# A change to a kernel

A Trainium2 kernel in raw Bass. Each change is traced through the code before it is run; then its result is given, and at the end why.

## The inputs

From the reference program:

~~~python
kernel_name = 'mk_prb_d1_jaxref_r4_178fbd'
_drawn_inputs = setup_inputs
def setup_inputs(seed: int=0):
    np.random.seed(seed)
    _w = jnp.asarray
    def _L0_attn_setup():
        import jax, jax.numpy as jnp
        import numpy as np
        B, T, DM = (4, 512, 256)
        H, DK, DV = (16, 64, 64)
        key = jax.random.key(seed)
        ks = jax.random.split(key, 6)
        s = 0.02
        x = jax.random.normal(ks[0], (B, T, DM), dtype=jnp.float32)
        Wq = jax.random.normal(ks[1], (H, DM, DK), dtype=jnp.float32) * s
        Wk = jax.random.normal(ks[2], (H, DM, DK), dtype=jnp.float32) * s
        Wv = jax.random.normal(ks[3], (H, DM, DV), dtype=jnp.float32) * s
        Wo = jax.random.normal(ks[4], (H * DV, DM), dtype=jnp.float32) * s
        bo = jnp.zeros((DM,), dtype=jnp.float32)
        return {'x': x, 'Wq': Wq, 'Wk': Wk, 'Wv': Wv, 'Wo': Wo, 'bo': bo}
    _L0_attn_in = _L0_attn_setup()
    def _L0_ffn_setup():
        import jax, jax.numpy as jnp
        import numpy as np
        B, S, D = (2, 512, 256)
        I = 128
        E = 16
        TOP_K = 2
        def _mlp(x, wg, wu, wd):
            return jnp.einsum('bsi,id->bsd', jax.nn.silu(x @ wg) * (x @ wu), wd)
        key = jax.random.key(seed)
        ks = jax.random.split(key, 10)
        sc_d = 1.0 / np.sqrt(D)
        sc_i = 1.0 / np.sqrt(I)
        return {'x': jax.random.normal(ks[0], (B, S, D), dtype=jnp.float32), 'gate_w': jax.random.normal(ks[1], (D, E), dtype=jnp.float32) * sc_d, 'gate_b': jnp.zeros((E,), dtype=jnp.float32), 'shared_wg': jax.random.normal(ks[2], (D, I), dtype=jnp.float32) * sc_d, 'shared_wu': jax.random.normal(ks[3], (D, I), dtype=jnp.float32) * sc_d, 'shared_wd': jax.random.normal(ks[4], (I, D), dtype=jnp.float32) * sc_i, 'experts_wg': jax.random.normal(ks[5], (E, D, I), dtype=jnp.float32) * sc_d, 'experts_wu': jax.random.normal(ks[6], (E, D, I), dtype=jnp.float32) * sc_d, 'experts_wd': jax.random.normal(ks[7], (E, I, D), dtype=jnp.float32) * sc_i}
    _L0_ffn_in = _L0_ffn_setup()
    _d = {'L0_attn_x': _L0_attn_in['x'], 'L0_attn_Wq': _L0_attn_in['Wq'], 'L0_attn_Wk': _L0_attn_in['Wk'], 'L0_attn_Wv': _L0_attn_in['Wv'], 'L0_attn_Wo': _L0_attn_in['Wo'], 'L0_attn_bo': _L0_attn_in['bo'], 'L0_ffn_gate_w': _L0_ffn_in['gate_w'], 'L0_ffn_gate_b': _L0_ffn_in['gate_b'], 'L0_ffn_shared_wg': _L0_ffn_in['shared_wg'], 'L0_ffn_shared_wu': _L0_ffn_in['shared_wu'], 'L0_ffn_shared_wd': _L0_ffn_in['shared_wd'], 'L0_ffn_experts_wg': _L0_ffn_in['experts_wg'], 'L0_ffn_experts_wu': _L0_ffn_in['experts_wu'], 'L0_ffn_experts_wd': _L0_ffn_in['experts_wd']}
    _x0 = _d['L0_attn_x']
    _d['L0_attn_x'] = jax.random.normal(jax.random.fold_in(jax.random.key(seed), 1), (16, 512, 256), dtype=_x0.dtype)
    del _x0
    return _d
def setup_inputs(seed=0):
    import zlib
    import numpy as np
    out = dict(_drawn_inputs(seed))
    spreads = {'L0_attn_bo': (0.0, 0.379), 'L0_ffn_gate_b': (0.0, 0.1)}
    factors = {'L0_attn_Wq': 8.0, 'L0_attn_Wk': 8.0, 'L0_attn_Wv': 5.061, 'L0_attn_Wo': 5.084}
    for name, (base, spread) in spreads.items():
        noise = np.random.default_rng([zlib.crc32(name.encode()), seed]).standard_normal(out[name].shape)
        drawn = base * np.exp(spread * noise) if base else spread * noise
        out[name] = jnp.asarray(drawn.astype(out[name].dtype))
    for name, factor in factors.items():
        out[name] = (out[name] * factor).astype(out[name].dtype)
    return out
~~~

## The kernel

This version passes the check below. Parts that the changes do not touch are left out, as marked.

~~~python
from contextlib import ExitStack
import numpy as np
import concourse.bass as bass
from concourse import mybir
F32 = mybir.dt.float32
F32R = mybir.dt.float32r
BF16 = mybir.dt.bfloat16
I32 = mybir.dt.int32
ALU = mybir.AluOpType
ACT = mybir.ActivationFunctionType
AX = mybir.AxisListType
P = 128
B, T, D = 16, 512, 256
H, DK = 16, 64
E, FF = 16, 128
KD = D // P
QT = T // P
NTOK = B * T
TT = NTOK // P
PAIRS = H // 2
HALVES = 2
HI, LO = 0, 1
SCALE = DK ** -0.5
EPS = 1e-5
MASKED = 1e30
# ... lines 26 to 29 left out
WPART = KD * FF
# ... lines 31 to 38 left out
DOWN_COLS = slice(2 * WPART, 3 * WPART)
# ... lines 40 to 43 left out
def stage_a(nc, ins, dram, keep):
    begun = keep["begun"]
    with ExitStack() as ctx:
        def sb(name, shape, dt=F32):
            return ctx.enter_context(nc.sbuf_tensor("a_" + name, shape, dt))
        def pb(name, shape, dt=F32):
# ... lines 50 to 52 left out
        ident = keep["ident"]
# ... lines 54 to 78 left out
        before = sb("before", [P, P], BF16)
# ... lines 80 to 90 left out
        row = sb("row", [P, 1])
# ... lines 92 to 134 left out
        def stage_view(n):
            return staged[:, n * H * DK:(n + 1) * H * DK].rearrange("p (h d) -> p h d", h=H)
        loads = []
        for src, which in ((wq_src, 0), (wk_src, 1)):
# ... lines 139 to 144 left out
        loads.append((wo_src, staged[:, 6 * H * DK:6 * H * DK + PAIRS * D].rearrange("p (j n) -> p j n", j=PAIRS),
                      [wo[:, hl, :, :] for hl in range(2)]))
        with nc.Block() as block:
            @block.sync
            def _(sp):
# ... lines 150 to 168 left out
                for src, view, _ in loads:
                    sp.dma_start(view, src).then_inc(stage_loaded, DMA)
                for n, name in enumerate(("wg", "wu", "wd")):
                    src = ins["L0_ffn_shared_" + name]
                    to = shared_in[:, n * WPART:(n + 1) * WPART]
                    if n < 2:
                        to, src = to.rearrange("p (k f) -> p k f", k=KD), src.rearrange("(k p) f -> p k f", p=P)
                    sp.dma_start(to, src).then_inc(stage_loaded, DMA)
# ... lines 177 to 185 left out
            def _(pool):
# ... lines 187 to 195 left out
                pool.memset(ident[:, :], 0.0).then_inc(made, 1)
                pool.memset(keep["mask"][:, :], 0.0).then_inc(made, 1)
                pool.wait_ge(made, 7)
                pool.affine_select(out=before[:, :], in_=before[:, :], compare_op=ALU.is_gt, fill=0.0, base=0,
                                   pattern=[[1, P]], channel_multiplier=-1).then_inc(made, 1)
                pool.affine_select(out=ident[:, :], in_=ident[:, :], compare_op=ALU.not_equal, fill=1.0, base=0,
                                   pattern=[[-1, P]], channel_multiplier=1).then_inc(made, 1)
                pool.affine_select(out=keep["mask"][:, T - P:T], in_=keep["mask"][:, T - P:T], compare_op=ALU.is_ge,
                                   fill=MASKED, base=0, pattern=[[-1, P]], channel_multiplier=1).then_inc(made, 1)
# ... lines 205 to 207 left out
                for n, (_, view, parts) in enumerate(loads):
# ... lines 209 to 215 left out
            def _(act):
# ... lines 217 to 223 left out
                act.activation(keep["ident_r"][:, :], ident[:, :], ACT.Copy)
                act.activation(gate_w_split[:, HI, :, :], gate_w[:, :, :], ACT.Copy).then_inc(gw_hi, 1)
# ... lines 226 to 228 left out
                def split_xt(b, g, r):
                    act.wait_ge(xnt_stored[r], START + g * DMA)
                    for k in range(KD):
                        act.wait_ge(xt_ready, START + b * KD + k + 1)
                        act.activation(xnt[r][:, HI, k, :], xt_ps[r][:, k, :], ACT.Copy).then_inc(hi_done, 1)
# ... lines 234 to 254 left out
                queries = staged[:, 0:KD * H * DK]
                act.activation(queries, queries, ACT.Copy, scale=-SCALE).then_inc(scaled, 1)
                act.wait_ge(scaled, 1)
                for _, view, parts in loads:
                    src = view if len(parts[HI].shape) == 3 else view.rearrange("p (j h) d -> p j h d", h=2)
                    act.activation(parts[HI], src, ACT.Copy).then_inc(stage_hi, 1)
                act.activation(shared[:, HI, :], shared_in[:, :], ACT.Copy).then_inc(shared_hi, 1)
                act.wait_ge(zero_stored, ZERO_PARTS * DMA)
            @block.vector
            def _(dve):
# ... lines 265 to 267 left out
                def moments(b, loads, r):
                    dve.wait_ge(x_loaded[r], loads * DMA)
                    for q in range(QT):
                        last = dve.bn_stats(stats[r][:, q, :], x_in[r][:, q, :])
                    last.then_inc(step, 1)
                    wait_apart(dve, step, b + 1, begun)
                    for q in range(QT):
                        last = dve.bn_aggr(mean_var[r][:, q, :], stats[r][:, q, :])
                    last.then_inc(mean_done, 1)
                def normalise(b, loads, r, free):
# ... lines 278 to 283 left out
                    for q in range(QT):
                        last = dve.tensor_scalar(xn[r][:, q, :], x_in[r][:, q, :], mean_var[r][:, q, 0:1],
                                                 rstd[r][:, q:q + 1], ALU.subtract, ALU.mult)
                    last.then_inc(xn_done, 1)
# ... lines 288 to 338 left out
                half = TT // 2
                for n in range(2):
                    then(dve.tensor_copy(tile_sum[:, n * half:(n + 1) * half, :],
# ... lines 342 to 354 left out
                for n in range(2):
                    part = spots[:, n * half:(n + 1) * half, :]
# ... lines 357 to 368 left out
            def _(pe):
                pe.wait_ge(made, MADE)
                pe.wait_ge(gw_split, 1)
                with pe.Fori(0, B // 2) as g:
                    for r in range(2):
# ... lines 374 to 376 left out
                        for k in range(KD):
                            for q in range(QT):
                                last = pe.transpose(xt_ps[r][:, k, q * P:(q + 1) * P], xn[r][:, q, k * P:(k + 1) * P],
                                                    ident[:, :])
                            last.then_inc(xt_ready, 1)
# ... lines 382 to 384 left out
                        for k in range(KD):
                            for wa, xb in PASSES:
                                n += 1
                                last = pe.matmul(lg_ps[r][:, :], gate_w_split[:, wa, k, :], xnt[r][:, xb, k, :],
                                                 start=(n == 1), stop=(n == KD * len(PASSES)))
                        last.then_inc(lg_ready, 1)
                        wait_apart(pe, lt_out, START + g * 2, begun)
                        wait_apart(pe, lg_out, START + b + 1, begun)
                        for q in range(QT):
                            last = pe.transpose(lt_ps[r][:, q, 0:E], logits_t[r][:, q * P:(q + 1) * P], ident[0:E, 0:E])
                        last.then_inc(lt_ready, 1)
                pe.wait_ge(both_ready, 1)
                flat = both[:, :, :].rearrange("p t e -> p (t e)")
                for n in range(2):
                    pe.matmul(xt_ps[0][:, n, :], before[:, :], flat[:, n * T:(n + 1) * T], start=True, stop=True)
                    last = pe.matmul(xt_ps[1][:, n, :], ones_b[:, :], flat[:, n * T:(n + 1) * T], start=True, stop=True)
                last.then_inc(rank_ready, 1)
MADE = 13
def stage_b(nc, ins, dram, keep):
    begun = keep["begun"]
    with ExitStack() as ctx:
        def sb(name, shape, dt=F32):
            return ctx.enter_context(nc.sbuf_tensor("b_" + name, shape, dt))
        def pb(name, shape, dt=F32):
# ... lines 409 to 412 left out
        ident, w = keep["ident"], keep["shared"]
# ... lines 414 to 446 left out
        def round_of(g, r, ahead):
            return g + (r + ahead) // DEEP
        with nc.Block() as block:
            @block.sync
            def _(sp):
# ... lines 452 to 457 left out
                def pack(expert):
                    for n, name in enumerate(("wg", "wu", "wd")):
                        to = dram["experts"][bass.ds(expert, 2), :, n * WPART:(n + 1) * WPART]
                        src = ins["L0_ffn_experts_" + name][bass.ds(expert, 2), :, :]
                        for k in range(KD if n < 2 else 1):
                            part = (to[:, :, k * FF:(k + 1) * FF], src[:, k * P:(k + 1) * P, :]) if n < 2 else (to, src)
# ... lines 464 to 488 left out
            def _(pool):
# ... lines 490 to 505 left out
            def _(pe):
                def transposes(b, g, r):
                    pe.wait_ge(rows_loaded[r], (g + 1) * DMA)
                    pe.wait_ge(xt_done, START + b * KD)
                    for k in range(KD):
                        for q in range(QT):
                            last = pe.transpose(xt_ps[:, k, q * P:(q + 1) * P], rows[r][:, q, k * P:(k + 1) * P],
                                                ident[:, :])
                        last.then_inc(xt_ready, 1)
                def step(b, g, r, there):
                    pe.wait_ge(xt_done, START + (b + 1) * KD)
                    pe.wait_ge(hidden_done, START + b)
                    for to, cols in ((gate_ps[r % 2], gate_cols), (up_ps[r % 2], up_cols)):
                        n = 0
                        for k in range(KD):
                            for wa, xb in PASSES:
                                n += 1
                                last = pe.matmul(to[:, :], w[:, wa, cols(k)], xt[r % 2][:, xb, k, :], start=(n == 1),
                                                 stop=(n == KD * len(PASSES)))
                    last.then_inc(gu_ready, 1)
# ... lines 526 to 529 left out
                    for q in range(QT):
                        for n, (ha, wb) in enumerate(PASSES):
                            last = pe.matmul(y_ps[:, q, :], hs[r % 2][:, ha, q * P:(q + 1) * P], w[:, wb, DOWN_COLS],
                                             start=(n == 0), stop=(n == len(PASSES) - 1))
                    last.then_inc(y_ready, 1)
# ... lines 535 to 537 left out
            def _(act):
                def split_xt(b, r):
                    for k in range(KD):
                        act.wait_ge(xt_ready, b * KD + k + 1)
                        act.activation(xt[r % 2][:, HI, k, :], xt_ps[:, k, :], ACT.Copy).then_inc(xt_hi, 1)
                def step(b, g, r, there):
# ... lines 544 to 549 left out
                    act.activation(hs[r % 2][:, HI, :], hidden[r % 2][:, :], ACT.Copy).then_inc(hs_hi, 1)
# ... lines 551 to 553 left out
            def _(dve):
# ... lines 555 to 593 left out
def stage_c(nc, dram, keep):
    begun = keep["begun"]
    with ExitStack() as ctx:
        def sb(name, shape, dt=F32):
            return ctx.enter_context(nc.sbuf_tensor("c_" + name, shape, dt))
        def pb(name, shape, dt=F32):
# ... lines 600 to 604 left out
        ident = keep["ident_r"]
        row = [sb(f"row{r}", [P, 1], I32) for r in range(DEEP)]
# ... lines 607 to 636 left out
        def round_of(g, r, ahead):
            return g + (r + ahead) // DEEP
        with nc.Block() as block:
            @block.sync
            def _(sp):
# ... lines 642 to 659 left out
            def _(pool):
# ... lines 661 to 690 left out
            def _(pe):
                def tick(t, g, r, there):
                    if there(2):
# ... lines 694 to 697 left out
                        for k in range(KD):
                            for s in range(SUB):
                                last = pe.transpose(xt_ps[r % 2][:, k, s * P:(s + 1) * P].bitcast(F32R), x[h][:, s, k * P:(k + 1) * P],
                                                    ident[:, :])
                        last.then_inc(xt_ready, 1)
                    if there(1):
# ... lines 704 to 708 left out
                        for part, cols in enumerate((gate_cols, up_cols)):
                            n = 0
                            for k in range(KD):
                                for wa, xb in PASSES:
                                    n += 1
                                    last = pe.matmul(gu_ps[o][:, part, :], w[h][:, wa, cols(k)], xt[o][:, xb, k, :],
                                                     start=(n == 1), stop=(n == KD * len(PASSES)))
                        last.then_inc(gu_ready, 1)
                    if there(0):
# ... lines 718 to 720 left out
                        for s in range(SUB):
                            for n, (ha, wb) in enumerate(PASSES):
                                last = pe.matmul(y_ps[r % 2][:, s, :], hs[r % 2][:, ha, s * P:(s + 1) * P],
                                                 w[r][:, wb, DOWN_COLS], start=(n == 0), stop=(n == len(PASSES) - 1))
                        last.then_inc(y_ready, 1)
# ... lines 726 to 728 left out
            def _(act):
                def split_weights(g, r):
                    act.wait_ge(w_loaded[r], (g + 1) * DMA)
                    act.activation(w[r][:, HI, :], w_in[r][:, :], ACT.Copy).then_inc(w_hi, 1)
                def take_y(t, g, r):
                    act.wait_ge(y_ready, START + t + 1)
                    act.wait_ge(y_stored[r], START + g * DMA)
                    act.activation(y[r][:, :, :], y_ps[r % 2][:, :, :], ACT.Copy).then_inc(y_done, 1)
                def tick(t, g, r, there):
                    if there(2):
# ... lines 739 to 741 left out
                        act.activation(xt[r % 2][:, HI, :, :], xt_ps[r % 2][:, :, :], ACT.Copy).then_inc(xt_hi, 1)
# ... lines 743 to 751 left out
                    if there(1):
# ... lines 753 to 755 left out
                        act.activation(hs[o][:, HI, :], hidden[o][:, :], ACT.Copy).then_inc(hs_hi, 1)
# ... lines 757 to 760 left out
            def _(dve):
                def look_up(t, r):
                    dve.tensor_copy(row[r][:, :], keep["weight_row"][:, bass.ds(t, 1)]).then_inc(row_done, 1)
                def tick(t, g, r, there):
                    if there(0) and there(FETCH):
                        dve.wait_ge(w_loaded[(r + 2) % DEEP], (round_of(g, r, 2) + 1) * DMA)
                        look_up(t + FETCH, (r + FETCH) % DEEP)
                    if there(2):
                        dve.wait_ge(xt_hi, t + 3)
                        dve.tensor_tensor(xt[r % 2][:, LO, :, :], xt_ps[r % 2][:, :, :],
                                          xt[r % 2][:, HI, :, :].bitcast(F32), ALU.subtract).then_inc(xt_done, 1)
                    if there(1):
                        o = (r + 1) % 2
                        dve.wait_ge(tanh_done, t + 2)
                        dve.scalar_tensor_tensor(gated[o][:, :], tanh[o][:, :], 1.0, gu_ps[o][:, 0, :], ALU.add, ALU.mult
                                                 ).then_inc(gated_done, 1)
                        dve.wait_ge(gated_done, t + 2)
                        dve.scalar_tensor_tensor(hidden[o][:, :], gated[o][:, :], 0.5, gu_ps[o][:, 1, :], ALU.mult,
                                                 ALU.mult).then_inc(hidden_done, 1)
                    if there(0) and there(3):
                        split_down(t + 3, (r + 3) % DEEP)
                    if there(1):
                        dve.wait_ge(hs_hi, t + 2)
                        dve.tensor_tensor(hs[o][:, LO, :], hidden[o][:, :], hs[o][:, HI, :].bitcast(F32),
                                          ALU.subtract).then_inc(hs_done, 1)
                def split_down(t, r):
                    dve.wait_ge(w_hi, t + 1)
                    dve.tensor_tensor(w[r][:, LO, DOWN_COLS], w_in[r][:, DOWN_COLS], w[r][:, HI, DOWN_COLS].bitcast(F32),
                                      ALU.subtract).then_inc(down_split, 1)
                for t in range(FETCH):
                    if t >= DEEP:
                        dve.wait_ge(w_loaded[t % DEEP], DMA)
                    look_up(t, t % DEEP)
                for t in range(3):
                    split_down(t, t)
                ticks(dve, 2, tick)
def stage_d(nc, dram, keep, out):
    begun = keep["begun"]
    with ExitStack() as ctx:
        def sb(name, shape, dt=F32):
            return ctx.enter_context(nc.sbuf_tensor("d_" + name, shape, dt))
        def sem(name):
            return ctx.enter_context(nc.semaphore("d_" + name))
        ident, mask = keep["ident_r"], keep["mask"]
        wqk, wv, wo = keep["wqk"], keep["wv"], keep["wo"]
        xnt = [sb(f"xnt{r}", [P, HALVES, KD, T], F32R) for r in range(2)]
        ks = [[sb(f"ks{r}{hl}", [P, T], F32R) for hl in range(HALVES)] for r in range(2)]
        qs = [[sb(f"qs{r}{hl}", [P, T], F32R) for hl in range(HALVES)] for r in range(2)]
        v = [sb(f"v{r}", [P, QT, 2 * P]) for r in range(2)]
        probs_at = nc.sbuf_base
        probs = sb("probs", [P, QT, 2, T])
        moved = nc.alloc_sbuf_tensor_at("d_probs_moved", [P, QT, 2, T], F32R, offset=probs_at)
        probs_t = {3: sb("probs_t3", [P, 2, 4, P]), 1: sb("probs_t1", [P, 2, 2, P]), 20: sb("probs_t20", [P, 2, 4, P])}
        out_t = [[sb(f"out_t{r}{hl}", [P, PAIRS // 2, T], F32R) for hl in range(HALVES)] for r in range(2)]
        bias = sb("bias", [P, QT, 2])
        total = {31: sb("total31", [P, 4]), 20: sb("total20", [P, 4])}
        inverse = {31: sb("inverse31", [P, 4]), 20: sb("inverse20", [P, 4])}
        base = [sb(f"base{r}", [P, QT, D]) for r in range(2)]
        half_sum = sb("half_sum", [P, QT, D])
        summed = sb("summed", [P, QT, D])
        routed = sb("routed", [P, 2, QT, D])
        ring = [ctx.enter_context(nc.psum_tensor(f"d_bank{n}", [P, T], F32)) for n in range(8)]
        xnt_loaded = [sem(f"xnt_loaded{r}") for r in range(2)]
        base_loaded = [sem(f"base_loaded{r}") for r in range(2)]
        stored = sem("stored")
        p_ready, p_hi, p_out = sem("p_ready"), sem("p_hi"), sem("p_out")
        v_ready = sem("v_ready")
        v_out = [sem(f"v_out{r}") for r in range(2)]
        s_ready, s_out = sem("s_ready"), sem("s_out")
        exp_done, inverse_done, norm_done = sem("exp_done"), sem("inverse_done"), sem("norm_done")
        t_ready = sem("t_ready")
        t_out = [sem(f"t_out{r}") for r in range(2)]
        w_ready, w_hi, w_out = sem("w_ready"), sem("w_hi"), sem("w_out")
        o_ready, o_out = sem("o_ready"), sem("o_out")
        gathered = [sem(f"gathered{q}") for q in range(QT)]
        weighted, first_added, routed_added = sem("weighted"), sem("first_added"), sem("routed_added")
        out_d = out.rearrange("b (q p) d -> b p q d", p=P)
        UNITS = B * PAIRS
        STEPS = range(-2, UNITS + 4)
        GROUP = PAIRS // 2
# ... lines 841 to 847 stand in the diff
            if kind[0] == "s":
                return 0 <= u + 1 < UNITS
            if kind in "kqv":
                return u + 2 < UNITS
            return 4 <= u if kind == "o" else 0 <= u < UNITS
        def emptied(kind, r, u):
            if kind[0] == "t":
                return t_out[r], 3 * u + FILL[int(kind[1:])] + 1
            if kind[0] == "s":
                last = {"s3": 3, "s1": 1, "s20": 0}[kind]
                return s_out, 8 * (u + 1) + NTH[last, r] + 1
            if kind in "kq":
                return p_out, 2 * (u + 2) + "kq".index(kind) + 1
            if kind == "v":
                return v_out[u % 2], (u + 2) // 2 + 1
            return (o_out, u - 3) if kind == "o" else (w_out, u + 1)
        banks, held = {}, [None] * 8
        for u in STEPS:
            for n, kind in enumerate(ORDER):
                at = ((u + 2) * len(ORDER) + n) % 8
                if there(kind, u):
                    r = n % 2 if kind[0] in "st" else 0
                    banks[kind, r, u] = at, held[at] and emptied(*held[at])
                    held[at] = kind, r, u
        def bank(kind, u, r=0):
            return ring[banks[kind, r, u][0]]
        with nc.Block() as block:
            @block.sync
            def _(sp):
                def load_xnt(b):
                    for k in range(KD):
                        sp.dma_start(xnt[b % 2][:, :, k, :].bitcast(F32), dram["xnt"][b].rearrange(
                            "p (a k t) -> p a k t", a=HALVES, k=KD)[:, :, k, :]).then_inc(xnt_loaded[b % 2], DMA)
                def load_base(b):
                    sp.dma_start(base[b % 2][:, :, :], dram["base"][b]).then_inc(base_loaded[b % 2], DMA)
                for b in range(2):
                    load_xnt(b)
                    load_base(b)
                for b in range(B):
                    if b + 2 < B:
                        sp.wait_ge(p_ready, 2 * PAIRS * (b + 1))
                        sp.wait_ge(v_ready, PAIRS * (b + 1))
                        load_xnt(b + 2)
                        sp.wait_ge(o_out, b * PAIRS + GROUP)
                        load_base(b + 2)
                    sp.wait_ge(o_out, (b + 1) * PAIRS)
                    sp.dma_start(out_d[b], summed[:, :, :]).then_inc(stored, DMA)
                sp.wait_ge(stored, B * DMA)
            @block.tensor
            def _(pe):
                def take(kind, u, r=0):
                    at, free = banks[kind, r, u]
                    if free is not None:
                        pe.wait_ge(*free)
                    return ring[at]
                def project(kind, u):
                    to, n = take(kind, u), u + 2
                    pe.wait_ge(xnt_loaded[n // PAIRS % 2], (n // PAIRS // 2 + 1) * KD * DMA)
                    first = True
                    for k in range(KD):
                        for wa, xb in PASSES:
                            last = pe.matmul(to[:, :], wqk[:, n % PAIRS, "qk".index(kind), wa, k, :],
                                             xnt[n // PAIRS % 2][:, xb, k, :], start=first,
                                             stop=(k == KD - 1 and (wa, xb) == PASSES[-1]))
                            first = False
                    last.then_inc(p_ready, 1)
                def project_v(u):
                    to, n = take("v", u), (u + 2) // 2
                    b, cols = n // 4, slice(n % 4 * 2 * P, (n % 4 + 1) * 2 * P)
                    for t in range(2):
                        tok = u % 2 * 2 + t
                        for k in range(KD):
                            for xa, wb in PASSES:
                                last = pe.matmul(to[:, t * 2 * P:(t + 1) * 2 * P], xnt[b % 2][:, xa, k, tok * P:(tok + 1) * P],
                                                 wv[:, wb, k, cols], start=(k == 0 and (xa, wb) == PASSES[0]),
# ... lines 923 to 938 stand in the diff
                    pe.wait_ge(p_out, 2 * (u + 1) + 2)
                    for i, at in PARTS[fill]:
                        cols = (i + 1) * P
                        for n, (qa, kb) in enumerate(PASSES):
                            for h in range(2):
                                last = pe.matmul(to[h][:, at * P:at * P + cols], qs[r][qa][half(h), i * P:(i + 1) * P],
                                                 ks[r][kb][half(h), 0:cols], start=(n == 0), stop=(n == len(PASSES) - 1))
                    last.then_inc(s_ready, 1)
                def weigh(u):
                    to = take("w", u)
                    for r in range(2):
                        pe.wait_ge(t_out[r], 3 * u + 3)
                        pe.wait_ge(v_out[r], u // 2 + 1)
                    for fill, parts in PARTS.items():
                        for i, at in parts:
                            for j in range(i + 1):
                                for h in range(2):
                                    col = u % 2 * P + h * DK
                                    last = pe.matmul(to[half(h), i * P:(i + 1) * P], v[u // 2 % 2][:, j, col:col + DK],
                                                     probs_t[fill][:, h, at + j, :], start=(j == 0), stop=(j == i))
                    last.then_inc(w_ready, 1)
                def project_out(u):
                    to, g, q = take("o", u), (u - 4) // GROUP, (u - 4) % GROUP
                    pe.wait_ge(w_out, (g + 1) * GROUP)
                    for j in range(GROUP):
                        for n, (oa, wb) in enumerate(PASSES):
                            last = pe.matmul(to[:, 0:D], out_t[g % 2][oa][:, j, q * P:(q + 1) * P],
                                             wo[:, wb, g % 2 * GROUP + j, :], start=(j == 0 and n == 0),
                                             stop=(j == GROUP - 1 and n == len(PASSES) - 1))
# ... lines 968 to 986 stand in the diff
                        project_out(u)
                    if attends:
                        weigh(u)
            @block.scalar
            def _(act):
# ... lines 992 to 999 stand in the diff
                    part = probs[:, i, h, 0:(i + 1) * P]
                    act.activation(part, part, ACT.Exp, bias=bias[:, i, h:h + 1], scale=-1.0,
                                   accum_out=total[which][:, at % 4:at % 4 + 1]).then_inc(exp_done, 1)
                def split_projected(kind, u):
                    n = 2 * (u + 2) + "kq".index(kind)
                    act.wait_ge(p_ready, n + 1)
                    act.activation((ks if kind == "k" else qs)[u % 2][HI][:, :], bank(kind, u)[:, :], ACT.Copy
                                   ).then_inc(p_hi, 1)
                def take_v(u):
                    n = (u + 2) // 2
                    act.wait_ge(v_ready, 2 * n + 1)
                    act.activation(v[n % 2][:, 0:2, :].rearrange("p q n -> p (q n)"), bank("v", u)[:, :], ACT.Copy
                                   ).then_inc(v_out[0], 1)
                def split_out(u):
                    g = u // GROUP
                    act.wait_ge(w_ready, u + 1)
                    act.activation(out_t[g % 2][HI][:, u % GROUP, :], bank("w", u)[:, :], ACT.Copy).then_inc(w_hi, 1)
                for u in STEPS:
# ... lines 1018 to 1028 stand in the diff
                        exponential(3, 1, u + 1)
                        exponential(1, 0, u + 1)
# ... lines 1031 to 1041 stand in the diff
                        exponential(0, 0, u + 1)
                        exponential(0, 1, u + 1)
            @block.vector
            def _(dve):
# ... lines 1046 to 1053 stand in the diff
                    dve.wait_ge(s_ready, 3 * (u + 1) + FILL[fill] + 1)
                    dve.tensor_tensor_reduce(out=probs[:, i, h, 0:cols], in0=bank(f"s{fill}", u, h)[:, at * P:at * P + cols],
                                             in1=mask[:, T - cols:T], scale=1.0, scalar=3e38, op0=ALU.add, op1=ALU.min,
                                             accum_out=bias[:, i, h:h + 1]).then_inc(s_out, 1)
                def invert(which, n):
                    dve.wait_ge(exp_done, 8 * n + (4 if which == 31 else 8))
                    dve.reciprocal(inverse[which][:, :], total[which][:, :]).then_inc(inverse_done, 1)
                def split_projected(kind, u):
                    n, to = 2 * (u + 2) + "kq".index(kind), (ks if kind == "k" else qs)[u % 2]
                    dve.wait_ge(p_hi, n + 1)
                    dve.tensor_tensor(to[LO][:, :], bank(kind, u)[:, :], to[HI][:, :].bitcast(F32), ALU.subtract
                                      ).then_inc(p_out, 1)
                def take_v(u):
                    n = (u + 2) // 2
                    dve.wait_ge(v_ready, 2 * n + 2)
                    dve.tensor_copy(v[n % 2][:, 2:4, :].rearrange("p q n -> p (q n)"), bank("v", u)[:, :]).then_inc(v_out[1], 1)
                def split_out(u):
                    to, j = out_t[u // GROUP % 2], u % GROUP
                    dve.wait_ge(w_hi, u + 1)
                    dve.tensor_tensor(to[LO][:, j, :], bank("w", u)[:, :], to[HI][:, j, :].bitcast(F32), ALU.subtract
                                      ).then_inc(w_out, 1)
                def add_out(u):
                    g, q = (u - 4) // GROUP, (u - 4) % GROUP
                    b = g // 2
                    if g % 2 == 0:
                        to, other = half_sum, base[b % 2]
                        dve.wait_ge(routed_added, b * QT + q + 1)
                    else:
                        to, other = summed, half_sum
                        if b:
                            dve.wait_ge(stored, b * DMA)
                        dve.wait_ge(o_out, u - 4)
                    dve.wait_ge(o_ready, u - 3)
                    dve.tensor_tensor(to[:, q, :], bank("o", u)[:, 0:D], other[:, q, :], ALU.add).then_inc(o_out, 1)
                for u in STEPS:
# ... lines 1089 to 1100 stand in the diff
                    if ahead:
# ... lines 1102 to 1113 stand in the diff
                        split_projected("q", u)
                    if there("o", u):
                        add_out(u)
                    if ahead:
                        invert(20, u + 1)
            @block.gpsimd
            def _(pool):
                def gather(b, q):
                    if b:
                        pool.wait_ge(routed_added, (b - 1) * QT + q + 1)
                    for n in range(2):
                        col = b * QT + q
                        pool.indirect_dma_start(
                            out=routed[:, n, q, :], out_offset=None, in_=dram["routed"][:, :],
                            in_offset=bass.IndirectOffsetOnAxis(ap=keep["slot"][n][:, col:col + 1], axis=0),
                            bounds_check=SLOTS - 1, oob_is_err=False).then_inc(gathered[q], DMA)
                def add_routed(b, q):
                    nth, col = b * QT + q, b * QT + q
                    pool.wait_ge(gathered[q], (b + 1) * 2 * DMA)
                    for n in range(2):
                        pool.tensor_scalar(routed[:, n, q, :], routed[:, n, q, :], keep["weight"][n][:, col:col + 1], 1.0,
                                           ALU.mult, ALU.mult).then_inc(weighted, 1)
                    pool.wait_ge(base_loaded[b % 2], (b // 2 + 1) * DMA)
                    pool.wait_ge(weighted, (nth + 1) * 2)
                    pool.tensor_tensor(base[b % 2][:, q, :], base[b % 2][:, q, :], routed[:, 0, q, :], ALU.add
                                       ).then_inc(first_added, 1)
                    pool.wait_ge(first_added, nth + 1)
                    pool.tensor_tensor(base[b % 2][:, q, :], base[b % 2][:, q, :], routed[:, 1, q, :], ALU.add
                                       ).then_inc(routed_added, 1)
                def normalise(i, h, n):
                    at, which = NTH[i, h], 31 if i in (3, 1) else 20
                    pool.wait_ge(inverse_done, 2 * n + 1 + at // 4)
                    part = probs[:, i, h, 0:(i + 1) * P]
                    pool.tensor_scalar(part, part, inverse[which][:, at % 4:at % 4 + 1], 1.0, ALU.mult, ALU.mult
                                       ).then_inc(norm_done, 1)
                for q in range(QT):
                    gather(0, q)
                for u in STEPS:
                    b, k = u // PAIRS, u % PAIRS
                    if there("s3", u):
                        for i in (3, 1):
                            for h in range(2):
                                normalise(i, h, u + 1)
                    if 0 <= u < UNITS:
                        if k < QT:
                            add_routed(b, k)
                        elif b + 1 < B:
                            gather(b + 1, k - QT)
                    if there("s20", u):
                        for i in (2, 0):
                            for h in range(2):
                                normalise(i, h, u + 1)
                for q in range(QT):
                    pool.wait_ge(gathered[q], B * 2 * DMA)
def program(nc, ins, out):
    with ExitStack() as ctx:
        def sb(name, shape, dt=F32):
            return ctx.enter_context(nc.sbuf_tensor(name, shape, dt))
        dram = {
            "xn": nc.dram_tensor("xn_rows", [B, P, QT, D], F32).ap(),
            "xnt": nc.dram_tensor("xnt_split", [B, P, HALVES * KD * T], F32).ap(),
            "base": nc.dram_tensor("base_rows", [B, P, QT, D], F32).ap(),
            "experts": nc.dram_tensor("expert_rows", [E, P, WROW], F32).ap(),
            "queued": nc.dram_tensor("queued_rows", [SLOTS, D], F32).ap(),
            "routed": nc.dram_tensor("routed_rows", [SLOTS, D], F32).ap(),
        }
        keep = {
            "begun": ctx.enter_context(nc.semaphore("begun")),
            "ident": sb("ident", [P, P]),
            "ident_r": sb("ident_r", [P, P], F32R),
            "mask": sb("mask", [P, T]),
            "wqk": sb("wqk_all", [P, PAIRS, 2, HALVES, KD, P], F32R),
            "wv": sb("wv_all", [P, HALVES, KD, H * DK], F32R),
            "wo": sb("wo_all", [P, HALVES, PAIRS, D], F32R),
            "shared": sb("shared_all", [P, HALVES, WROW], F32R),
            "weight": [sb(f"weight{n}", [P, TT]) for n in range(2)],
            "slot": [sb(f"slot{n}", [P, TT], I32) for n in range(2)],
            "weight_row": sb("weight_row", [P, SLOT_TILES], I32),
        }
        stage_a(nc, ins, dram, keep)
        stage_b(nc, ins, dram, keep)
        stage_c(nc, dram, keep)
        stage_d(nc, dram, keep, out)
NAMES = ["L0_attn_x", "L0_attn_Wq", "L0_attn_Wk", "L0_attn_Wv", "L0_attn_Wo", "L0_attn_bo", "L0_ffn_gate_w",
         "L0_ffn_gate_b", "L0_ffn_shared_wg", "L0_ffn_shared_wu", "L0_ffn_shared_wd", "L0_ffn_experts_wg",
# ... lines 1199 to 1212 left out
~~~

## The check

Each version is built for the chip and then run in the instruction-level simulator with its race detector on. The run must end, and the outputs must be finite and agree with the reference within bounds. A version can fail by a data race, a semaphore race, a deadlock, NaN or inf, wrong values, a read of memory that it has not written, or a refusal by the build. The simulator fills memory that was never written with NaN and refuses most reads of bytes that still belong to an earlier tile. The race detector takes semaphore waits and drains, with what follows from them, as order. Queue order serves between TensorE's matmuls and transposes, except in the row-tile case below; on another engine it does not order a compute instruction's write after an earlier compute instruction's read, whatever the distance. It also counts as data races, when nothing orders them, two engines on one PSUM bank and 32-partition quadrant, reads included; two matmuls from different row tiles of one tiling mode into one bank and quadrant; and two Pool instructions in which different Q7 cores both read or both write the same 16 partitions, the cores being counted from each operand's start partition. A wait on an engine's compute instruction covers its earlier compute instructions. Most reads of SBUF or PSUM bytes last written under another tensor's name are refused, padding included.

## Change 1, to the kernel above

~~~diff
--- before.py
+++ after.py
@@ -841,7 +841,7 @@
         NTH = {(3, 0): 0, (3, 1): 1, (1, 0): 2, (1, 1): 3, (2, 0): 4, (2, 1): 5, (0, 0): 6, (0, 1): 7}
         FILL = {3: 0, 1: 1, 20: 2}
         PARTS = {3: ((3, 0),), 1: ((1, 0),), 20: ((2, 0), (0, 3))}
-        ORDER = ("t3", "t3", "t1", "t1", "s3", "s3", "s1", "s1", "k", "v", "t20", "t20", "s20", "s20", "q", "o", "w")
+        ORDER = ("s3", "s3", "s1", "s1", "t3", "t3", "t1", "t1", "k", "v", "s20", "s20", "t20", "t20", "q", "o", "w")
         def half(r):
             return slice(r * DK, (r + 1) * DK)
         def there(kind, u):
@@ -923,16 +923,13 @@
                                                  stop=(k == KD - 1 and (xa, wb) == PASSES[-1]))
                     last.then_inc(v_ready, 1)
                 def transposes(fill, u):
-                    to = [take(f"t{fill}", u, r) for r in range(2)]
+                    to = [take(f"t{fill}", u, h) for h in range(2)]
                     pe.wait_ge(norm_done, 8 * u + NTH[PARTS[fill][-1][0], 1] + 1)
-                    slots = sum(i + 1 for i, _ in PARTS[fill])
                     for i, at in PARTS[fill]:
-                        for h in range(2):
-                            for j in range(i + 1):
-                                for r in range(2):
-                                    off = (h * slots + at + j) * DK
-                                    last = pe.transpose(to[r][:, off:off + DK].bitcast(F32R),
-                                                        moved[half(r), i, h, j * P:(j + 1) * P], ident[half(r), half(r)])
+                        for j in range(i + 1):
+                            for h in range(2):
+                                last = pe.transpose(to[h][:, (at + j) * P:(at + j + 1) * P].bitcast(F32R),
+                                                    moved[:, i, h, j * P:(j + 1) * P], ident[:, :])
                     last.then_inc(t_ready, 1)
                 def scores(fill, u):
                     to, r = [take(f"s{fill}", u, h) for h in range(2)], (u + 1) % 2
@@ -968,19 +965,19 @@
                     last.then_inc(o_ready, 1)
                 for u in STEPS:
                     attends = 0 <= u < UNITS
+                    if there("s3", u):
+                        scores(3, u)
+                        scores(1, u)
                     if attends:
                         transposes(3, u)
                         transposes(1, u)
-                    if there("s3", u):
-                        scores(3, u)
-                        scores(1, u)
                     if there("k", u):
                         project("k", u)
                         project_v(u)
+                    if there("s20", u):
+                        scores(20, u)
                     if attends:
                         transposes(20, u)
-                    if there("s20", u):
-                        scores(20, u)
                     if there("q", u):
                         project("q", u)
                     if there("o", u):
@@ -992,8 +989,8 @@
                 def take_probs(fill, u):
                     act.wait_ge(t_ready, 3 * u + FILL[fill] + 1)
                     slots = probs_t[fill].shape[2]
-                    act.activation(probs_t[fill][:, :, :, half(0)], bank(f"t{fill}", u)[:, 0:2 * slots * DK].rearrange(
-                        "p (h j n) -> p h j n", h=2, n=DK), ACT.Copy).then_inc(t_out[0], 1)
+                    act.activation(probs_t[fill][:, 0, :, :].rearrange("p j n -> p (j n)"),
+                                   bank(f"t{fill}", u)[:, 0:slots * P], ACT.Copy).then_inc(t_out[0], 1)
                 def exponential(i, h, n):
                     at, which = NTH[i, h], 31 if i in (3, 1) else 20
                     act.wait_ge(s_out, 8 * n + at + 1)
@@ -1018,11 +1015,11 @@
                     attends, ahead = 0 <= u < UNITS, there("s3", u)
                     if 0 <= u - 1 < UNITS:
                         split_out(u - 1)
+                    if ahead:
+                        exponential(3, 0, u + 1)
                     if attends:
                         take_probs(3, u)
                         take_probs(1, u)
-                    if ahead:
-                        exponential(3, 0, u + 1)
                     if there("k", u):
                         split_projected("k", u)
                     if ahead:
@@ -1031,11 +1028,11 @@
                         exponential(1, 1, u + 1)
                     if there("v", u) and u % 2 == 0:
                         take_v(u)
-                    if attends:
-                        take_probs(20, u)
                     if ahead:
                         exponential(2, 0, u + 1)
                         exponential(2, 1, u + 1)
+                    if attends:
+                        take_probs(20, u)
                     if there("q", u):
                         split_projected("q", u)
                     if ahead:
@@ -1046,8 +1043,8 @@
                 def take_probs(fill, u):
                     dve.wait_ge(t_ready, 3 * u + FILL[fill] + 1)
                     slots = probs_t[fill].shape[2]
-                    dve.tensor_copy(probs_t[fill][:, :, :, half(1)], bank(f"t{fill}", u, 1)[:, 0:2 * slots * DK].rearrange(
-                        "p (h j n) -> p h j n", h=2, n=DK)).then_inc(t_out[1], 1)
+                    dve.tensor_copy(probs_t[fill][:, 1, :, :].rearrange("p j n -> p (j n)"),
+                                    bank(f"t{fill}", u, 1)[:, 0:slots * P]).then_inc(t_out[1], 1)
                 def maximum(i, h, u):
                     fill = 20 if i in (2, 0) else i
                     at, cols = dict(PARTS[fill])[i], (i + 1) * P
@@ -1089,12 +1086,13 @@
                     attends, ahead = 0 <= u < UNITS, there("s3", u)
                     if 0 <= u - 1 < UNITS:
                         split_out(u - 1)
+                    if ahead:
+                        maximum(3, 0, u)
+                        maximum(3, 1, u)
                     if attends:
                         take_probs(3, u)
                         take_probs(1, u)
                     if ahead:
-                        maximum(3, 0, u)
-                        maximum(3, 1, u)
                         maximum(1, 0, u)
                     if there("k", u):
                         split_projected("k", u)
@@ -1102,12 +1100,13 @@
                         maximum(1, 1, u)
                     if there("v", u) and u % 2:
                         take_v(u)
-                    if attends:
-                        take_probs(20, u)
                     if ahead:
                         invert(31, u + 1)
                         maximum(2, 0, u)
                         maximum(2, 1, u)
+                    if attends:
+                        take_probs(20, u)
+                    if ahead:
                         maximum(0, 0, u)
                         maximum(0, 1, u)
                     if there("q", u):
~~~

### Trace

Step 1. The diff, hunk by hunk.
- `ORDER`: within a step, s3 and s1 move ahead of t3 and t1, and s20 ahead of t20. This alters the ring positions and so which bank each fill waits on.
- `transposes`: 64-row blocks become full 128x128 transposes of `moved[:, i, h, ...]` with `ident[:, :]`. Bank h now holds head h.
- PE step loop: `scores(3)` and `scores(1)` precede `transposes(3)` and `transposes(1)`, and `scores(20)` precedes `transposes(20)`.
- ACT `take_probs`: writes `probs_t[fill][:, 0, :, :]` from bank r=0.
- ACT step loop: `exponential(3, 0, u + 1)` goes before the takes of 3 and 1. `take_probs(20, u)` goes after the exponentials of part 2.
- DVE `take_probs`: writes `probs_t[fill][:, 1, :, :]` from bank r=1.
- DVE step loop: `maximum(3, 0, u)` and `maximum(3, 1, u)` go before the takes of 3 and 1. `take_probs(20, u)` goes after `maximum(2, 0, u)` and `maximum(2, 1, u)`.

Step 2. Transpose shapes. Fill 3 has i=3, at=0, j=0..3, so columns 0 to 511 of one bank. Fill 1 has j=0..1, columns 0 to 255. Fill 20 has (2,0) in slots 0..2 and (0,3) in slot 3, again 512 columns. The takes read `0:slots * P`, with slots = `probs_t[fill].shape[2]` = 4, 2, 4, exactly what is written. Output is 4-byte F32R in a 2 KiB bank, legal by the Trainium skill's page on PSUM. Each transpose puts keys on 128 partitions and queries on 128 columns, and `weigh` reads `probs_t[fill][:, h, at + j, :]` in that layout. `ident_r` is [P, P], copied whole in stage A. The layout change closes.

Step 3. Ring waits. The step holds 17 entries, so entry n replaces entry n-8, or n+9 of the step before. At a middle step: s3 waits on v(u-1) and on `maximum(0, 0)` of u-1. s1 waits on `maximum(0, 1)` of u-1 and on ACT's take of t20(u-1). t3 waits on DVE's take of t20(u-1) and on q(u-1). t1 waits on o(u-1) and w(u-1). k and v wait on s3 of the same step, s20 on s1, t20 on t3, q and o on t1, w on k.

Step 4. Can those waits close a cycle? t1's wait on w(u-1) is `w_out, u`, met by DVE's `split_out(u - 1)` at the head of step u. k and v need `maximum(3, ...)`, which needs only `scores(3, u)`, issued first. s20 needs `maximum(1, ...)`, behind DVE's takes of 3 and 1, whose transposes stand before s20 on PE. t20 needs `norm_done` 8u+8, fed by `invert(20, u)` at the end of DVE step u-1. At u=-2 and u=-1 the transposes are absent and older holders or None stand in. In the last steps scores are absent and the holders are older still. No cycle appears in the printed order, and the increments of `t_out`, `s_out` and `exp_done` keep their sequence.

Step 5. `probs` has one buffer: `probs = sb("probs", [P, QT, 2, T])`, with `moved` at the same offset, `probs_at`. Unit u+1 is written there by `maximum` (`out=probs[:, i, h, 0:cols]`), rewritten by ACT's Exp and Pool's `normalise`, and unit u is read from it by `transposes`. What keeps unit u+1 out until unit u has been read?

Step 6. Before the change the guard was on DVE: `take_probs(3, u)` waits `t_ready, 3 * u + FILL[fill] + 1`, then `maximum(3, 0, u)` followed in the queue. A wait on PE's transposes therefore preceded the overwrite. After the change `maximum(3, 0, u)` comes first.

Step 7. By hand at u=0. At u=-1 unit 0 fills `probs`. At u=0 PE issues `scores(3, 0)`, bringing `s_ready` to 4, then `scores(1, 0)`, then `transposes(3, 0)`, which waits `norm_done` 2 and its banks. DVE's `maximum(3, 0, 0)` waits `s_ready` 3*1+0+1 = 4 and writes `probs[:, 3, 0, 0:512]` for unit 1. `transposes(3, 0)` reads `moved[:, 3, 0, ...]`, the same bytes, for unit 0. It stands behind the scores on PE, so `s_ready` 4 says nothing of it. Does any earlier DVE wait cover it? `t_ready` 1 is first awaited in `take_probs(3, 0)`, now after the write. Does the transpose wait on the maximum, making order in the other direction? Its waits are `norm_done` 2 and the bank releases for t3, none of which is `s_out` for unit 1. Nothing orders the two.

Step 8. Pool has the same exposure. `normalise(3, h, 0)` reads and writes `probs[:, 3, h, ...]` once `inverse_done` reaches 1. DVE does not wait on `norm_done` itself; it reached that only through `t_ready`. `maximum(3, 0, 0)` may therefore meet Pool's last access to unit 0 as well.

Step 9. Part 2 repeats it. `maximum(2, 0, u)` writes `probs[:, 2, 0, 0:384]` after `s_ready` 3(u+1)+3, while `transposes(20, u)` stands after `scores(20, u)`. `take_probs(20, u)`, which held the wait, now comes later. Parts 1 and 0 stay guarded: `maximum(1, 0, u)` follows `take_probs(1, u)` and `maximum(0, 0, u)` follows `take_probs(20, u)`.

Step 10. Remaining buffers. `inverse31` is rewritten by `invert(31, u + 1)` after DVE's `take_probs(1, u)`, whose transposes waited on Pool, so it holds. `inverse20` is rewritten after `take_probs(20, u)`. `probs_t` is refilled after `t_ready`, and PE's `weigh(u - 1)` precedes those transposes. `total31` is rewritten by an Exp that waits on a maximum queued after DVE's earlier `invert`, itself counted through `s_out`, so it holds.

Step 11. Weighing. Layout, bank counts and progress hold up. The single `probs` buffer loses its guard for parts 3 and 2: unit u+1's maxima write what unit u's transposes, and possibly Pool's normalisation, still access. Wrong values would follow on a schedule where the write lands first, but the race detector should report the unordered pair first, from u=0 on. The forecast is a data race in SBUF on `probs`.

Verdict before the run: it fails with a data race (chance of passing: 3 in 100).

### Result

The version failed with a data race.

~~~text
RaceCondition: Single-core race (core 0)
WRITE(d_probs) without proper synchronization with prior op READ(d_probs_moved_3009) which is PE instruction #2649, but this WRITE is only synchronized with PE instructions through #2642.
Prior Instruction I-3242 :  PE Matmult wait:S[d_norm_done]>=2 out=[dt.float32r@d_bank6_set:[[512, 128], [1, 128]]] in=[dt.float32r@ident_r_set:[[128, 128], [1, 128]], dt.float32r@d_probs_moved_3009_set+3072:[[4096, 128], [1, 128]]] start_tensor_calc=True stop_tensor_calc=True is_transpose=True tile_size=(128, 128) tile_position=(0, 0) 
Current Instruction I-23517 : DVE TENSOR_TENSOR_REDUCE_ADD_MIN wait:S[d_s_ready]>=4 out=[dt.float32@d_probs_set+3072:[[4096, 128], [1, 512]], dt.float32@d_bias_set+6:[[8, 128], [1, 1]]] in=[dt.float32@d_bank2_set:[[512, 128], [1, 512]], dt.float32@mask_set:[[512, 128], [1, 512]], 300000000000000000000000000000000000000, 1] isa_opcode=174 verify=True op_name=TENSOR_TENSOR_REDUCE_ADD_MIN rd1_en=True subdim=0 shape=CustomDveShape.TTSS imm2=0.0 row=1 perf_max=0 stateful=False 
~~~

## Trying a fix

Step 7 names it, steps 8 and 9 its extent. DVE I-23517 is `maximum(3, 0, 0)`, whose `d_s_ready` 4 covers PE only through #2642; #2649, I-3242, is `transposes(3, 0)`. `maximum` needs its own `t_ready` wait, which also carries Pool's `norm_done`.

~~~diff
--- before.py
+++ after.py
@@ -1049,4 +1049,6 @@
                     fill = 20 if i in (2, 0) else i
                     at, cols = dict(PARTS[fill])[i], (i + 1) * P
+                    if u >= 0:
+                        dve.wait_ge(t_ready, 3 * u + FILL[fill] + 1)
                     dve.wait_ge(s_ready, 3 * (u + 1) + FILL[fill] + 1)
                     dve.tensor_tensor_reduce(out=probs[:, i, h, 0:cols], in0=bank(f"s{fill}", u, h)[:, at * P:at * P + cols],
~~~

Each maximum now follows the transposes of the same fill for unit u, and through them Pool's normalisation. The risk is a deadlock. Fill 3's transposes need only releases and `norm_done` from step u-1; fill 20's need s1 maxima and t3 takes, both earlier on DVE. ACT's t3 take needs only `maximum(3, 0, u)`. No cycle appears, and at u=-1 the wait is skipped. A fault hidden behind the first remains possible. Chance of passing: 90 in 100.

The patched version passed the check.

The run confirms that this one wait, with the change otherwise whole, clears the race without deadlock; the patched version was not run on a chip. It cures the fault, giving up overlap of the part 3 and 2 maxima with unit u's transposes. For parts 1 and 0 it repeats a wait.

"both earlier on DVE" is false: ACT takes t3's bank 0. "needs only `maximum(3, 0, u)`" omits `t_ready`.

## Why change 1 failed

The check's rule decides: semaphore waits and what follows from them make order, and here the writer's wait did not reach the reader.

Before the change two things protected parts 3 and 2: DVE's takes stood before those maxima, and PE's transposes stood before the scores, so `s_ready` covered them too.

A chip can meet this fault and compute wrong values: the Trainium skill's architecture page calls unsynchronised access to the same memory by parallel engines a real hazard.

The trace in hindsight. The forecast was right, and step 7 decided it. Step 6 names only one of two guards, and the "only through `t_ready`" of step 8 is false: in the original PE loop the transposes preceded the scores, so the `s_ready` wait covered the transposes too, and through them Pool. The fault needed both moves.

The recounted ring agrees with the message: s3 at u=0 takes position 34, bank 2, and t3 position 38, bank 6. The failing run settles the pair in step 7. It leaves open step 8's Pool pair and step 9's part 2 pair, since it stopped at its first report; by the code both are likely real. The patched version orders both pairs, because each maximum from u=0 on follows a `t_ready` wait on transposes that had themselves waited on `norm_done`. Its pass bears out step 4's finding that no wait closes a cycle, with the new wait included.

To carry over. When per-unit work is reordered around a single-buffered tile, look for the wait that kept the next unit's writer behind the last reader, and check that the writer's remaining waits still cover that reader.
